# A change to a kernel

A Trainium2 kernel in Tile. Each change is traced through the code before it is run; then its result is given, and at the end why.

## The inputs

From the reference program:

~~~python
kernel_name = 'mk_recurrent_d1_jaxref_r4_bd9711'
_drawn_inputs = setup_inputs
def setup_inputs(seed: int=0):
    np.random.seed(seed)
    _w = jnp.asarray
    def _L0_attn_setup():
        import jax, jax.numpy as jnp
        import numpy as np
        BH = 32
        BW = 32
        key = jax.random.key(seed)
        k1, k2, k3, k4 = jax.random.split(key, 4)
        B, S, K, N = (2, 512, 1024, 1024)
        data = jax.random.normal(k1, (B, S, K), dtype=jnp.float32)
        weight = jax.random.normal(k2, (N, K), dtype=jnp.float32) * 0.02
        bias = jax.random.normal(k3, (N,), dtype=jnp.float32) * 0.02
        Nb, Kb = (N // BH, K // BW)
        block_on = jax.random.uniform(k4, (Nb, Kb)) < 0.3
        mask = jnp.repeat(jnp.repeat(block_on, BH, axis=0), BW, axis=1).astype(jnp.int32)
        return {'data': data, 'mask': mask, 'weight': weight, 'bias': bias}
    _L0_attn_in = _L0_attn_setup()
    def _L0_ffn_setup():
        import jax, jax.numpy as jnp
        import numpy as np
        import math
        B, S, IN, OUT = (4, 512, 1024, 1024)
        E, R, K = (8, 64, 128)
        SCALE = 64.0 / 64.0
        MULTIPLIER = 1.0
        key = jax.random.key(seed)
        ks = jax.random.split(key, 6)
        return {'x': jax.random.normal(ks[0], (B, S, IN), jnp.float32), 'W_org': jax.random.normal(ks[1], (OUT, IN), jnp.float32) * 0.02, 'lora_down': jax.random.normal(ks[2], (E, IN, R), jnp.float32) * 0.02, 'lora_up': jax.random.normal(ks[3], (E, R, OUT), jnp.float32) * 0.02, 'lora_keys': jax.random.normal(ks[4], (E, K), jnp.float32), 'Wq': jax.random.normal(ks[5], (K, IN), jnp.float32) * 0.02}
    _L0_ffn_in = _L0_ffn_setup()
    _d = {'L0_attn_data': _L0_attn_in['data'], 'L0_attn_mask': _L0_attn_in['mask'], 'L0_attn_weight': _L0_attn_in['weight'], 'L0_attn_bias': _L0_attn_in['bias'], 'L0_ffn_W_org': _L0_ffn_in['W_org'], 'L0_ffn_lora_down': _L0_ffn_in['lora_down'], 'L0_ffn_lora_up': _L0_ffn_in['lora_up'], 'L0_ffn_lora_keys': _L0_ffn_in['lora_keys'], 'L0_ffn_Wq': _L0_ffn_in['Wq']}
    _x0 = _d['L0_attn_data']
    _d['L0_attn_data'] = jax.random.normal(jax.random.fold_in(jax.random.key(seed), 1), (2, 1024, 1024), dtype=_x0.dtype)
    del _x0
    return _d
def setup_inputs(seed=0):
    import zlib
    import numpy as np
    out = dict(_drawn_inputs(seed))
    spreads = {}
    factors = {'L0_attn_bias': 8.0,
     'L0_ffn_lora_down': 8.0,
     'L0_ffn_lora_up': 8.0,
     'L0_ffn_lora_keys': 8.0,
     'L0_ffn_Wq': 8.0}
    for name, (base, spread) in spreads.items():
        noise = np.random.default_rng([zlib.crc32(name.encode()), seed]).standard_normal(out[name].shape)
        drawn = base * np.exp(spread * noise) if base else spread * noise
        out[name] = jnp.asarray(drawn.astype(out[name].dtype))
    for name, factor in factors.items():
        out[name] = (out[name] * factor).astype(out[name].dtype)
    return out
~~~

## The kernel

This version passes the check below. Parts that the changes do not touch are left out, as marked.

~~~python
import math
from contextlib import ExitStack
import concourse.bass as bass
import concourse.tile as tile
from concourse import mybir
from concourse._compat import with_exitstack
from concourse.masks import make_identity
F32 = mybir.dt.float32
F32R = mybir.dt.float32r
BF16 = mybir.dt.bfloat16
I32 = mybir.dt.int32
AF = mybir.ActivationFunctionType
ALU = mybir.AluOpType
AX = mybir.AxisListType
P = 128
B = 2
S = 1024
D = 1024
NKT = D // P
NH = 512
NQ = 256
TPB = S // P
E_, R_, KQ = 8, 64, 128
EPS = 1e-5
NWARM = 13
# ... lines 26 to 43 left out
):
    nc = tc.nc
    def open_pool(name, bufs=1, **kw):
        cm = tc.tile_pool(name=name, bufs=bufs, reuse_waits="tile", **kw)
        return cm, cm.__enter__()
    def close(*cms):
        for cm in cms:
            cm.__exit__(None, None, None)
    cpool = ctx.enter_context(tc.tile_pool(name="const", bufs=1))
    small = ctx.enter_context(tc.tile_pool(name="small", bufs=2))
    wpool = ctx.enter_context(tc.tile_pool(name="wslot", bufs=2))
    xpool = ctx.enter_context(tc.tile_pool(name="xg", bufs=2))
    natp = ctx.enter_context(tc.tile_pool(name="natf", bufs=1))
    dram = ctx.enter_context(tc.tile_pool(name="dram", bufs=1, space=bass.MemoryType.DRAM))
    late_cms = []
    for_late = lambda name, bufs: (late_cms.insert(0, open_pool(name, bufs)), late_cms[0][1])[1]
    c0pool = for_late("const0", 1)
    stash_p = for_late("stash", 8)
    stage_l = for_late("stage_l", 2)
    fold_cms = []
    for_fold = lambda name, bufs: (fold_cms.insert(0, open_pool(name, bufs, side="right")), fold_cms[0][1])[1]
    cupool = for_fold("cu", 5)
    stage = for_fold("stage", 2)
    ps_acc = ctx.enter_context(tc.tile_pool(name="ps_acc", bufs=4, space=bass.MemoryType.PSUM))
    ps_w = ctx.enter_context(tc.tile_pool(name="ps_w", bufs=2, space=bass.MemoryType.PSUM))
    ps_s = ctx.enter_context(tc.tile_pool(name="ps_s", bufs=2, space=bass.MemoryType.PSUM))
    ident = cpool.tile([P, P], F32, name="ident")
    make_identity(nc, ident)
    ones_r = c0pool.tile([P, P], F32R, name="ones_r")
    nc.vector.memset(ones_r.bitcast(F32), 1.0)
    inv_s = c0pool.tile([P, P], F32R, name="inv_s")
    nc.vector.memset(inv_s.bitcast(F32), 1.0 / S)
    mhalf = cpool.tile([P, 1], F32, name="mhalf")
    nc.vector.memset(mhalf, -0.5)
    ebase = cpool.tile([P, E_], F32, name="ebase")
    nc.vector.memset(ebase, math.e)
    misc = c0pool.tile([P, 3, NH], F32, name="misc")
    expand = misc[:, 0, :].bitcast(BF16)
    nc.vector.memset(expand, 1.0)
    ex4 = expand.rearrange("p (kb i) -> p kb i", i=32)
    nc.gpsimd.affine_select(
        out=ex4, in_=ex4, compare_op=ALU.is_ge, fill=0.0, base=0,
        pattern=[[-4, 32], [0, 32]], channel_multiplier=1,
    )
    nc.gpsimd.affine_select(
        out=ex4, in_=ex4, compare_op=ALU.is_ge, fill=0.0, base=3,
        pattern=[[4, 32], [0, 32]], channel_multiplier=-1,
    )
    pick4 = cpool.tile([P, 4], F32, name="pick4")
    nc.vector.tensor_reduce(pick4, ident.rearrange("p (a j) -> p j a", j=4), AX.X, ALU.add)
    keys_sb = c0pool.tile([P, E_], F32, name="keys_sb")
    bias_bc = c0pool.tile([P, D], F32, name="bias_bc")
    wq_sb = misc[:, 1:3, :].rearrange("p h n -> p (h n)")
    m_sb = cpool.tile([P, NKT, 32], F32, name="m_sb")
    rstd = cpool.tile([P, B * TPB], F32, name="rstd")
    bias_t = cpool.tile([P, NKT], F32, name="bias_t")
    mr1 = cpool.tile([P, 2, TPB], F32, name="mr1")
    xlate = [cupool.tile([P, D], F32, name="xlate", tag="cu") for _ in range(4)]
    acc = [cupool.tile([P, D], F32, name="acc0", tag="cu")]
    xg = {}
    means = {}
    raw = natp.tile([P, 7, 4, P], F32, name="raw")
    raw_flat = raw.rearrange("p a j n -> p (a j n)")
    turns = [0]
    def nat_tile(dt=F32):
        k = turns[0] % 3
        turns[0] += 1
        v = raw_flat[:, k * D : (k + 1) * D]
        return v if dt == F32 else v.bitcast(dt)
    stat = {}
    def bn(t, xn, h):
        if t not in stat:
            stat[t] = small.tile([P, 2, 6], F32, name="st", bufs=4)
        nc.vector.bn_stats(stat[t][:, h, :], xn[:, h * NH : (h + 1) * NH])
    def rstd_of(t):
        mv = small.tile([P, 2], F32, name="mv", bufs=10)
        nc.vector.bn_aggr(mv, stat[t])
        ve = small.tile([P, 1], F32, name="ve", bufs=3)
        nc.vector.tensor_scalar(ve, mv[:, 1:2], EPS, None, ALU.add)
        nc.gpsimd.tensor_tensor(rstd[:, t : t + 1], ve, mhalf, ALU.pow)
        means[t] = mv[:, 0:1]
    def shift_of(t):
        mr = small.tile([P, 1], F32, name="mr", bufs=3)
        nc.vector.tensor_scalar(mr, means[t], rstd[:, t : t + 1], -1.0, ALU.mult, ALU.mult)
        stat[t] = mr
    def norm(t, src, dst):
        nc.scalar.activation(dst, src, AF.Identity, bias=stat[t], scale=rstd[:, t : t + 1])
    def nat_stats(i):
        t = TPB + i
        xn = nat_tile()
        nc.sync.dma_start(xn, x[t * P : (t + 1) * P, :])
        bn(t, xn, 0)
        bn(t, xn, 1)
        mv = small.tile([P, 2], F32, name="mv", bufs=10)
        nc.vector.bn_aggr(mv, stat[t])
        ve = small.tile([P, 1], F32, name="ve", bufs=3)
        nc.vector.tensor_scalar(ve, mv[:, 1:2], EPS, None, ALU.add)
        nc.gpsimd.tensor_tensor(mr1[:, 1, i : i + 1], ve, mhalf, ALU.pow)
        nc.vector.tensor_copy(mr1[:, 0, i : i + 1], mv[:, 0:1])
    def act_stats(i):
# ... lines 144 to 146 left out
        sm = small.tile([P, 2], F32, name="sm2")
        nc.scalar.activation(xn, xn, AF.Copy, accum_out=sm[:, 0:1])
        neg = small.tile([P, 1], F32, name="neg1")
        nc.vector.tensor_scalar(neg, sm[:, 0:1], -1.0 / D, None, ALU.mult)
        nc.vector.tensor_scalar(mr1[:, 0, i : i + 1], sm[:, 0:1], 1.0 / D, None, ALU.mult)
        nc.scalar.activation(xn, xn, AF.Square, bias=neg, accum_out=sm[:, 1:2])
        ve = small.tile([P, 1], F32, name="ve", bufs=3)
        nc.vector.tensor_scalar(ve, sm[:, 1:2], 1.0 / D, EPS, ALU.mult, ALU.add)
        nc.gpsimd.tensor_tensor(mr1[:, 1, i : i + 1], ve, mhalf, ALU.pow)
    def group(b, g):
        if (b, g) not in xg:
            xg[(b, g)] = xpool.tile([P, NKT, 2, NH], F32R, name="xgrp", tag="xg")
        return xg[(b, g)]
    turned = {}
    def turn(key, src_cols):
        pool, tag = ((ps_s, "ps_s"), (ps_w, "psw"))[len(turned) % 2]
        pt = pool.tile([P, 4, P], F32, name="pt", tag=tag)
        for k in range(4):
            nc.tensor.transpose(pt[:, k, :], src_cols(k), ident)
        turned[key] = pt
    mean_ps = {}
    staged = {}
    def spread_means(b, g):
        ps = ps_s.tile([P, 4, P], F32, name="mean_ps", tag="ps_s")
        for j in range(4):
            nc.tensor.transpose(ps[:, j, :], means[b * TPB + 4 * g + j].to_broadcast([P, P]), ident)
        ps = ps.rearrange("p j t -> p (j t)")
        mean_ps[(b, g)] = ps
    def xprep(b, g, kt):
        dst = group(b, g)
        t0 = b * S + g * NH
        st = stage.tile([P, NH], F32, name="xt", tag="st", bufs=6)
        nc.sync.dma_start(st, xT[kt * P : (kt + 1) * P, t0 : t0 + NH])
        nc.vector.tensor_tensor(st, st, mean_ps[(b, g)], ALU.subtract)
        nc.scalar.copy(dst[:, kt, 0, :], st)
        staged[("x", g, kt)] = st
    def xprep_lo(b, g, kt, eng=nc.vector):
        st = staged.pop(("x", g, kt))
        dst = group(b, g)
        eng.tensor_tensor(dst[:, kt, 1, :], st, dst[:, kt, 0, :].bitcast(F32), ALU.subtract)
    def xpreps(b, g, kts):
        for kt in kts:
            xprep(b, g, kt)
        for kt in kts:
            xprep_lo(b, g, kt)
    msum = {}
    spread = {}
    def mask_sum(qr, c, mt, eng, part=0):
        if qr not in msum:
            msum[qr] = small.tile([P, 2, 2], F32, name="s2")
        o = msum[qr][:, part, c : c + 1]
        if eng is nc.scalar:
            nc.scalar.activation(mt.bitcast(F32), mt, AF.Copy, accum_out=o)
        else:
            nc.vector.tensor_reduce(o, mt, AX.X, ALU.add)
    def mask_join(qr):
        m = msum[qr]
        nc.vector.tensor_tensor(m[:, 0, 1:2], m[:, 0, 1:2], m[:, 1, 1:2], ALU.add)
    def mask_spread(qr):
        r4 = small.tile([P, 2, 4], BF16, name="r4")
        nc.vector.scalar_tensor_tensor(
            r4, msum[qr][:, 0, :].unsqueeze(2).to_broadcast([P, 2, 4]), 0.0,
            pick4.unsqueeze(1).to_broadcast([P, 2, 4]), ALU.is_gt, ALU.mult,
        )
        spread[qr] = r4
    def mask_apply_mm(qr):
        r4 = spread[qr]
        mp = ps_s.tile([P, NKT, 8], F32, name="mp", tag="ps_s")
        for kt in range(NKT):
            nc.tensor.matmul(
                mp[:, kt, :], lhsT=expand[:, kt * P : (kt + 1) * P],
                rhs=r4.rearrange("p a b -> p (a b)"), start=True, stop=True,
            )
        spread[qr] = mp
    def mask_apply_cp(qr):
        nc.vector.tensor_copy(m_sb[:, :, 8 * qr : 8 * (qr + 1)], spread[qr])
    def mask_part(qr, c, mt=None):
        if mt is None:
            mt = nat_tile(I32)
        else:
            mt = stage_l.tile([P, D], I32, name="mt", tag="ac", bufs=1)
        nc.sync.dma_start(mt, mask[2 * qr + c])
        mask_sum(qr, c, mt, nc.scalar)
        if c == 1:
            mask_spread(qr)
            mask_apply_mm(qr)
            mask_apply_cp(qr)
    def new_slot():
        return wpool.tile([P, NKT, 2, NH], F32R, name="slot", tag="w")
    def s_mul(dst, h, kt):
        st = stage.tile([P, NH], F32, name="ws", tag="st", bufs=6)
        nc.sync.dma_start(st, wT[kt * P : (kt + 1) * P, h * NH : (h + 1) * NH])
        v = st.rearrange("p (b i) -> p b i", i=32)
        nc.vector.tensor_tensor(
            v, v, m_sb[:, kt, 16 * h : 16 * (h + 1)].unsqueeze(2).to_broadcast([P, 16, 32]), ALU.mult
        )
        nc.scalar.copy(dst[:, kt, 0, :], st)
        staged[("s", h, kt)] = st
    def s_lo(dst, h, kt):
        st = staged.pop(("s", h, kt))
        nc.vector.tensor_tensor(dst[:, kt, 1, :], st, dst[:, kt, 0, :].bitcast(F32), ALU.subtract)
    csel = {}
    def coeffs(b):
        def sums():
            xs = xsum
            rows = []
            for h in range(2):
                ps = ps_s.tile([P, 4, P], F32, name="xrow", tag="ps_s")
                for k in range(4):
                    nc.tensor.transpose(ps[:, k, :], xs[:, 4 * h + k : 4 * h + k + 1].to_broadcast([P, P]), ident)
                rows.append(ps.rearrange("p k i -> p (k i)"))
            csel[b] = rows
        def halves():
            hi = cupool.tile([P, 2, NH], F32R, name="mh", tag="cu")
            lo = cupool.tile([P, 2, NH], F32R, name="ml", tag="cu")
            for h in range(2):
                v = acc[b][:, h * NH : (h + 1) * NH]
                nc.scalar.copy(hi[:, h, :], v)
                nc.vector.tensor_tensor(lo[:, h, :], v, hi[:, h, :].bitcast(F32), ALU.subtract)
            csel[b] = hi, lo
        def query():
            qh = small.tile([P, 2], F32, name="qh")
            for h in range(2):
                if b == 0:
                    hi, lo = csel[b]
                    mp = ps_s.tile([P, NH], F32, name="mxp", tag="ps_s")
                    nc.tensor.matmul(mp, lhsT=inv_s, rhs=hi[:, h, :], start=True, stop=False)
                    nc.tensor.matmul(mp, lhsT=inv_s, rhs=lo[:, h, :], start=False, stop=True)
                else:
                    mp = csel[b][h]
                junk = stage_l.tile([P, NH], F32, name="junk", tag="g", bufs=2)
                nc.vector.scalar_tensor_tensor(
                    junk, mp, 1.0, wq_sb[:, h * NH : (h + 1) * NH], ALU.mult, ALU.mult, accum_out=qh[:, h : h + 1]
                )
            qb = small.tile([P, P], F32, name="qb", bufs=1)
            nc.vector.tensor_tensor(
                qb, qh[:, 0:1].to_broadcast([P, P]), qh[:, 1:2].to_broadcast([P, P]), ALU.add
            )
            csel[b] = qb
        def scores():
            sp = ps_s.tile([P, E_], F32, name="sp", tag="ps_s")
            nc.tensor.matmul(sp, lhsT=csel[b], rhs=keys_sb, start=True, stop=True)
            sc = small.tile([P, E_], F32, name="sc")
            nc.vector.tensor_scalar(sc, sp, (1.0 if b == 0 else 1.0 / S) / math.sqrt(KQ), None, ALU.mult)
            mx = small.tile([P, 1], F32, name="mx")
            nc.vector.tensor_reduce(mx, sc, AX.X, ALU.max)
            nc.vector.tensor_scalar(sc, sc, mx, None, ALU.subtract)
            ex = small.tile([P, E_], F32, name="ex")
            nc.gpsimd.tensor_tensor(ex, ebase, sc, ALU.pow)
            csel[b] = ex
        def soft():
            ex = csel[b]
            sm = small.tile([P, 1], F32, name="sm")
            nc.vector.tensor_reduce(sm, ex, AX.X, ALU.add)
            rs = small.tile([P, 1], F32, name="rs")
            nc.vector.reciprocal(rs, sm)
            c = small.tile([P, 4], F32, name="c")
            e2 = ex.rearrange("p (j two) -> p two j", two=2)
            for h in range(2):
                q = slice(64 * h, 64 * (h + 1))
                nc.vector.tensor_scalar(c[q, :], e2[q, h, :], rs[q, :], None, ALU.mult)
            csel[b] = c
        return (halves if b == 0 else sums), query, scores, soft
    cu = {}
    def scale_up(b, h, homes=()):
        cu[(b, h)] = []
        for c in range(4):
            t = cupool.tile([P, 2, NH], F32R, name="cut", tag="cu")
            st = homes[c] if c < len(homes) else stage.tile([P, NH], F32, name="us", tag="st", bufs=6)
# ... lines 316 to 319 left out
            nc.vector.scalar_tensor_tensor(
                t[:, 1, :], st, s, hi.bitcast(F32), ALU.mult, ALU.subtract
            )
            cu[(b, h)].append(t)
    def y_prep(b, h, kt):
        ds = stage.tile([P, 4, P], F32, name="ds", tag="st", bufs=6)
        nc.sync.dma_start(ds, down[kt])
        ws = stage.tile([P, NH], F32, name="wo", tag="st", bufs=6)
        nc.sync.dma_start(ws, worgT[kt * P : (kt + 1) * P, h * NH : (h + 1) * NH])
        dhi = stage.tile([P, 4, P], F32R, name="dhi", bufs=2)
        dlo = stage.tile([P, 4, P], F32R, name="dlo", bufs=2)
        nc.scalar.copy(dhi, ds)
        nc.vector.tensor_tensor(dlo, ds, dhi.bitcast(F32), ALU.subtract)
        staged[(b, h, kt)] = dhi, dlo, ws
    def y_mul(b, h, kt):
        dhi, dlo, ws = staged[(b, h, kt)]
        u = cu[(b, h)]
        ps = ps_w.tile([P, NH], F32, name="psw", tag="psw")
        for c in range(4):
            nc.tensor.matmul(ps, lhsT=dhi[:, c, :], rhs=u[c][:, 0, :], start=c == 0, stop=False)
            nc.tensor.matmul(ps, lhsT=dhi[:, c, :], rhs=u[c][:, 1, :], start=False, stop=False)
            nc.tensor.matmul(ps, lhsT=dlo[:, c, :], rhs=u[c][:, 0, :], start=False, stop=c == 3)
        staged[(b, h, kt)] = ps, ws
    def y_sum(b, h, kt):
        ps, ws = staged[(b, h, kt)]
        nc.vector.tensor_tensor(ws, ws, ps, ALU.add)
    def y_hi(dst, b, h, kt):
        nc.scalar.copy(dst[:, kt, 0, :], staged[(b, h, kt)][1])
    def y_add(dst, b, h, kt):
        y_sum(b, h, kt)
        y_hi(dst, b, h, kt)
    def y_lo(dst, b, h, kt):
        ps, ws = staged.pop((b, h, kt))
        nc.vector.tensor_tensor(dst[:, kt, 1, :], ws, dst[:, kt, 0, :].bitcast(F32), ALU.subtract)
    def y_fin(dst, b, h, kt):
        y_add(dst, b, h, kt)
        y_lo(dst, b, h, kt)
    stash = {}
    def open_gemm(b, i, w, c0=0, n=NH):
        ps = ps_acc.tile([P, NH], F32, name="acc_ps", tag="acc_ps")[:, :n]
        g, j = divmod(i, 4)
        xs = xg[(b, g)]
        cols = slice(j * P, (j + 1) * P)
        wc = slice(c0, c0 + n)
        def part(k0, k1, between=None):
            for kt in range(k0, k1):
                nc.tensor.matmul(ps, lhsT=xs[:, kt, 0, cols], rhs=w[:, kt, 0, wc], start=kt == 0, stop=False)
                if between:
                    between(kt)
                nc.tensor.matmul(ps, lhsT=xs[:, kt, 0, cols], rhs=w[:, kt, 1, wc], start=False, stop=False)
                nc.tensor.matmul(ps, lhsT=xs[:, kt, 1, cols], rhs=w[:, kt, 0, wc], start=False, stop=kt == NKT - 1)
        return ps, part
    def gemm(b, i, w, c0=0, n=NH):
        ps, part = open_gemm(b, i, w, c0, n)
        part(0, NKT)
        return ps
    def s_evac(o, ps, b, i, c0, n):
        if b == 0 and i < 4:
            nc.vector.tensor_tensor(o, ps, bias_bc[:, c0 : c0 + n], ALU.add)
        else:
            t = b * TPB + i
            nc.vector.scalar_tensor_tensor(
                o, ps, rstd[:, t : t + 1], bias_bc[:, c0 : c0 + n], ALU.mult, ALU.add
            )
    def y_evac(o, ps, b, i):
        t = b * TPB + i
        nc.scalar.activation(o, ps, AF.Silu, scale=1.0 if t < 4 else rstd[:, t : t + 1])
    def quarter_evac(i, qr, ps):
        if qr == 0:
            stash[(0, 0, i)] = stash_p.tile([P, NH], F32, name="stash", tag="stash")
        c0 = qr * NQ
        s_evac(stash[(0, 0, i)][:, c0 : c0 + NQ], ps, 0, i, c0, NQ)
    def tile_evac(kind, b, h, i, ps):
        mine = stash_p.tile([P, NH], F32, name="stash", tag="stash")
        if kind == "s":
            s_evac(mine, ps, b, i, h * NH, NH)
        else:
            y_evac(mine, ps, b, i)
        stash[(b, h, i)] = mine
    def final_evac(kind, b, h, i, ps):
        mine = stage_l.tile([P, NH], F32, name="mine", tag="g", bufs=2)
        if kind == "s":
            s_evac(mine, ps, b, i, h * NH, NH)
        else:
            y_evac(mine, ps, b, i)
        res = stash[(b, h, i)]
        nc.vector.tensor_tensor(res, res, mine, ALU.mult)
        t = b * TPB + i
        at = slice(t * P, (t + 1) * P), slice(h * NH, (h + 1) * NH)
        nc.gpsimd.dma_start(res, x[at], accum_op=ALU.add)
        out_stores.append((out[at], res))
    late_stores = []
    def store_late():
        while late_stores:
            nc.scalar.dma_start(*late_stores.pop(0))
    out_stores = []
    def store_out(keep=0, eng=nc.scalar):
        while len(out_stores) > keep:
            eng.dma_start(*out_stores.pop(0))
    sum_stores = []
    def store_sums():
        while sum_stores:
            nc.gpsimd.dma_start(*sum_stores.pop(0))
    split_at = {}
    pending = []
    def flush():
        while pending:
            pending.pop(0)()
    def phase(kind, b, h, w, final, jobs):
        for i in range(TPB):
            flush()
            if (b, h, i) in split_at:
                ps, part = open_gemm(b, i, w)
                part(0, 4)
                split_at[(b, h, i)]()
                part(4, NKT)
            else:
                ps = gemm(b, i, w)
            if final:
                pending.append(J(final_evac, kind, b, h, i, ps))
            else:
                pending.append(J(tile_evac, kind, b, h, i, ps))
            for job in jobs(i):
                job()
    J = lambda f, *a: (lambda: f(*a))
    s0 = new_slot()
    ramp = wpool.tile([P, 4, 2, D], F32, name="ramp", tag="w")
    mh = [ramp[:, q, :, :].bitcast(I32) for q in range(2)]
    wh = [ramp[:, 2 + q, :, :].rearrange("p a (k n) -> p (a k) n", n=NQ) for q in range(2)]
    xr = [acc[0]] + [nat_tile() for _ in range(3)]
    xr += xlate
    g0 = group(0, 0)
    sums = {}
    squares = {}
    def x_load(i, parts=1):
        n = D // parts
        for h in range(parts):
            nc.sync.dma_start(xr[i][:, h * n : (h + 1) * n], x[i * P : (i + 1) * P, h * n : (h + 1) * n])
    def mask_load(q):
        for c in range(2):
            nc.sync.dma_start(mh[q][:, c, :], mask[2 * q + c])
    def w_load(q, k0):
        nc.sync.dma_start(
            wh[q][:, k0 : k0 + 4, :],
            wT[k0 * P : (k0 + 4) * P, q * NQ : (q + 1) * NQ].rearrange("(k p) n -> p k n", p=P),
        )
    def w_mul(q, k0, eng, n=2):
        v = wh[q][:, k0 : k0 + n, :].rearrange("p k (b i) -> p k b i", i=32)
        eng.tensor_tensor(
            v, v, m_sb[:, k0 : k0 + n, 8 * q : 8 * (q + 1)].unsqueeze(3).to_broadcast([P, n, 8, 32]), ALU.mult
        )
    def w_hi(q, k0, n=2):
        nc.scalar.copy(s0[:, k0 : k0 + n, 0, q * NQ : (q + 1) * NQ], wh[q][:, k0 : k0 + n, :])
    def w_lo(q, k0, eng=nc.vector, n=2):
        c = slice(q * NQ, (q + 1) * NQ)
        eng.tensor_tensor(
            s0[:, k0 : k0 + n, 1, c], wh[q][:, k0 : k0 + n, :], s0[:, k0 : k0 + n, 0, c].bitcast(F32), ALU.subtract
        )
    def x_turn(i, h):
        turn((i, h), lambda k: xr[i][:, (4 * h + k) * P : (4 * h + k + 1) * P])
    def x_hi(i, h):
        nc.scalar.copy(g0[:, 4 * h : 4 * h + 4, 0, i * P : (i + 1) * P], turned[(i, h)])
    def x_lo(i, h):
        c = slice(i * P, (i + 1) * P)
        nc.vector.tensor_tensor(
            g0[:, 4 * h : 4 * h + 4, 1, c], turned[(i, h)], g0[:, 4 * h : 4 * h + 4, 0, c].bitcast(F32), ALU.subtract
        )
    def x_stats(i, h):
        bn(i, xr[i], h)
    def mean_sum(i):
        sums[i] = small.tile([P, 1], F32, name="sum")
        nc.scalar.activation(xr[i], xr[i], AF.Copy, accum_out=sums[i])
    def mean_of(i):
        m = small.tile([P, 1], F32, name="mean")
        nc.vector.tensor_scalar(m, sums[i], 1.0 / D, None, ALU.mult)
        means[i] = m
    def square_sum(i, h):
        if h == 0:
            squares[i] = small.tile([P, 4], F32, name="sq")
            neg = small.tile([P, 1], F32, name="neg")
            nc.vector.tensor_scalar(neg, means[i], -1.0, None, ALU.mult)
            stat[i] = neg
        junk = stage_l.tile([P, NH], F32, name="junk", tag="g", bufs=2)
        for q in range(2):
            c = slice(h * NH + q * NQ, h * NH + (q + 1) * NQ)
            nc.scalar.activation(
                junk[:, :NQ], xr[i][:, c], AF.Square, bias=stat[i], accum_out=squares[i][:, 2 * h + q : 2 * h + q + 1]
            )
    def rstd_from(i):
        ve = small.tile([P, 1], F32, name="ve", bufs=3)
        nc.vector.tensor_reduce(ve, squares[i], AX.X, ALU.add)
        nc.vector.tensor_scalar(ve, ve, 1.0 / D, EPS, ALU.mult, ALU.add)
        nc.gpsimd.tensor_tensor(rstd[:, i : i + 1], ve, mhalf, ALU.pow)
    def x_norm(i):
        norm(i, xr[i], xr[i])
    def x_norm_half(i, h):
        v = xr[i][:, h * NH : (h + 1) * NH]
        norm(i, v, v)
    def add_acc(i, eng, h=None):
        c = slice(0, D) if h is None else slice(h * NH, (h + 1) * NH)
        eng.tensor_tensor(acc[0][:, c], acc[0][:, c], xr[i][:, c], ALU.add)
    with tc.manual_schedule(engines={mybir.EngineType.PE, mybir.EngineType.DVE, mybir.EngineType.Activation, mybir.EngineType.Pool}):
        x_load(0, 2)
# ... lines 523 to 534 left out
        nc.sync.dma_start(wq_sb, wq)
        nc.sync.dma_start(keys_sb, keysT)
        nc.sync.dma_start(bias_t, biasT)
        warm = ps_acc.tile([P, 4, P], F32, name="warm", tag="acc_ps")
        def warm_up(n):
            for _ in range(n):
                nc.tensor.matmul(
                    warm, lhsT=ones_r, rhs=ones_r.unsqueeze(1).to_broadcast([P, 4, P]), start=True, stop=True
                )
        warm_up(NWARM)
        x_stats(0, 0)
        x_stats(0, 1)
        rstd_of(0)
        shift_of(0)
        x_norm_half(0, 0)
        x_norm_half(0, 1)
        x_turn(0, 0)
        x_turn(0, 1)
        warm_up(NWARM2)
        x_stats(1, 0)
        x_stats(1, 1)
        rstd_of(1)
        mask_sum(0, 0, mh[0][:, 0, :], nc.vector)
        x_hi(0, 0)
        mask_sum(0, 1, mh[0][:, 1, NH:], nc.scalar, 1)
        mask_sum(0, 1, mh[0][:, 1, :NH], nc.vector)
        mask_join(0)
        mask_spread(0)
        shift_of(1)
        mask_apply_mm(0)
        warm_up(3)
        mask_apply_cp(0)
        x_hi(0, 1)
        x_norm_half(1, 0)
        w_mul(0, 0, nc.vector, 1)
        w_mul(0, 1, nc.vector, 1)
        w_mul(0, 2, nc.gpsimd)
        x_lo(0, 0)
        x_turn(1, 0)
        warm_up(4)
        w_hi(0, 0, 1)
        w_hi(0, 1, 1)
        w_lo(0, 0, nc.vector, 1)
        w_lo(0, 1, nc.vector, 1)
        w_hi(0, 2)
        p0, t0 = open_gemm(0, 0, s0, 0, NQ)
        p1, t1 = open_gemm(0, 1, s0, 0, NQ)
        keep_busy = lambda kt: warm_up((3, 2, 4, 0)[kt])
        t0(0, 2, keep_busy)
        w_lo(0, 2)
        t0(2, 4, keep_busy)
        x_hi(1, 0)
        x_lo(1, 0)
        w_mul(0, 4, nc.gpsimd)
        w_mul(0, 6, nc.gpsimd)
        w_hi(0, 4)
        x_norm_half(1, 1)
        w_hi(0, 6)
        w_lo(0, 4, nc.gpsimd)
        w_lo(0, 6, nc.gpsimd)
        t1(0, 2)
        x_turn(1, 1)
        t1(2, 4)
        x_lo(0, 1)
        x_hi(1, 1)
        x_stats(2, 0)
        x_stats(2, 1)
        rstd_of(2)
        mask_sum(1, 0, mh[1][:, 0, :], nc.scalar)
        t0(4, 8)
        x_lo(1, 1)
        shift_of(2)
        add_acc(1, nc.gpsimd)
        x_norm_half(2, 0)
        x_norm_half(2, 1)
        x_stats(3, 0)
        x_stats(3, 1)
        t1(4, 7)
        x_turn(2, 0)
        t1(7, 8)
        x_hi(2, 0)
        x_turn(2, 1)
        rstd_of(3)
        x_lo(2, 0)
        x_hi(2, 1)
        shift_of(3)
        add_acc(2, nc.gpsimd)
        x_norm_half(3, 0)
        x_norm_half(3, 1)
        x_lo(2, 1)
        mask_sum(1, 1, mh[1][:, 1, :], nc.vector)
        mask_spread(1)
        p2, t2 = open_gemm(0, 2, s0, 0, NQ)
        t2(0, 4)
        x_turn(3, 0)
        t2(4, 6)
        x_hi(3, 0)
        mask_apply_mm(1)
        t2(6, 8)
        x_turn(3, 1)
        x_lo(3, 0)
        x_hi(3, 1)
        mask_apply_cp(1)
        for k0 in range(0, 8, 2):
            w_mul(1, k0, nc.vector if k0 < 4 else nc.gpsimd)
        x_lo(3, 1)
        p3, t3 = open_gemm(0, 3, s0, 0, NQ)
        t3(0, 8)
        for k0 in range(0, 8, 2):
            w_hi(1, k0)
        mean_sum(6)
        mean_sum(7)
        w_lo(1, 0)
        quarter_evac(0, 0, p0)
        w_lo(1, 2)
        w_lo(1, 4, nc.gpsimd)
        w_lo(1, 6, nc.gpsimd)
        x_stats(4, 0)
        x_stats(4, 1)
        x_stats(5, 0)
        rstd_of(4)
        quarter_evac(1, 0, p1)
        x_stats(5, 1)
        q0, u0 = open_gemm(0, 0, s0, NQ, NQ)
        u0(0, 8)
        shift_of(4)
        x_norm(4)
        rstd_of(5)
        mean_of(6)
        mean_of(7)
        q1, u1 = open_gemm(0, 1, s0, NQ, NQ)
        u1(0, 3)
        spread_means(0, 1)
        u1(3, 8)
        add_acc(3, nc.gpsimd)
        quarter_evac(2, 0, p2)
        shift_of(5)
        xprep(0, 1, 0)
        xprep(0, 1, 1)
        x_norm(5)
        xprep_lo(0, 1, 0)
        quarter_evac(3, 0, p3)
        q2, u2 = open_gemm(0, 2, s0, NQ, NQ)
        u2(0, 8)
        q3, u3 = open_gemm(0, 3, s0, NQ, NQ)
        u3(0, 8)
        for kt in range(2, 6):
            xprep(0, 1, kt)
            xprep_lo(0, 1, kt - 1, nc.gpsimd if kt == 4 else nc.vector)
            if kt == 4:
                quarter_evac(0, 1, q0)
            square_sum(6 + (kt - 2) // 2, kt % 2)
        xprep(0, 1, 6)
        xprep_lo(0, 1, 5, nc.gpsimd)
        xprep(0, 1, 7)
        xprep_lo(0, 1, 6)
# ... lines 691 to 693 left out
        rstd_from(7)
        q4, u4 = open_gemm(0, 4, s0)
        u4(0, 8)
        shift_of(6)
        shift_of(7)
        x_norm(6)
        x_norm(7)
        add_acc(4, nc.vector)
        quarter_evac(2, 1, q2)
        add_acc(5, nc.vector)
        quarter_evac(3, 1, q3)
        add_acc(6, nc.vector)
        for h in range(2):
            add_acc(7, nc.vector, h)
        halves, query, scores, soft = coeffs(0)
        halves()
        y00 = new_slot()
        q5, u5 = open_gemm(0, 5, s0)
        u5(0, 8)
        q6, u6 = open_gemm(0, 6, s0)
        u6(0, 4)
        query()
# ... lines 716 to 724 left out
        tile_evac("s", 0, 0, 6, q6)
        q7, u7 = open_gemm(0, 7, s0)
        u7(0, 8)
        for k in range(NKT):
            y_mul(0, 0, k)
            if k == 0:
                tile_evac("s", 0, 0, 7, q7)
            y_sum(0, 0, k)
            if k + 2 < NKT:
                y_prep(0, 0, k + 2)
            y_hi(y00, 0, 0, k)
# ... lines 736 to 738 left out
        def mix_jobs(dst, b, h, i):
            if i == 0:
                y_prep(b, h, 0)
            if i + 1 < NKT:
                y_prep(b, h, i + 1)
            y_mul(b, h, i)
            if i + 1 < NKT:
                pending.insert(0, J(y_add, dst, b, h, i))
                pending.append(J(y_lo, dst, b, h, i))
            else:
                pending.insert(0, J(y_fin, dst, b, h, i))
        y01 = new_slot()
# ... lines 751 to 775 left out
        xv = dram.tile([4, P, 7, NH], F32, name="xv")
        yu = dram.tile([4, P, 4, 4, P], F32, name="yu")
        xsum = small.tile([P, NKT], F32, name="xsum", bufs=1)
        rows = {}
        rows_d = dram.tile([2 * TPB, P], F32, name="rows_d")
        def spread_stats():
            ps = ps_s.tile([2 * TPB, P], F32, name="row_ps", tag="ps_s")
            nc.tensor.transpose(ps, mr1.rearrange("p w t -> p (w t)"), ident)
            flat = small.tile([2 * TPB, P], F32, name="flat", bufs=1)
            nc.scalar.copy(flat, ps)
            nc.gpsimd.dma_start(rows_d, flat)
            for w, what in enumerate(("mean", "rstd")):
                t = nat_tile()
                src = rows_d[w * TPB : (w + 1) * TPB, :].rearrange("t p -> (t p)")
                nc.gpsimd.dma_start(t, src.partition_broadcast(P))
                rows[what] = t.rearrange("p (g n) -> p g n", g=2)
        wide = {}
        def wide_load(j, half):
            if half == 0:
                pair = lambda n: cupool.tile([P, 2, NH], F32, name=n, tag="cu")
                if j == 0:
                    tt = [stash_p.tile([P, NH], F32, name="tt", tag="stash") for _ in range(2)]
                    wide[0] = pair("ac"), tt, nat_tile().rearrange("p (g n) -> p g n", g=2)
                elif j == 1:
                    wide[1] = stage_l.tile([P, 2, NH], F32, name="ac", tag="ac", bufs=1), None, None
                elif j == 2:
                    tt = pair("tt")
                    wide[2] = wide[0][0], [tt[:, 0], tt[:, 1]], wide[0][2]
                else:
                    wide[3] = wide[1]
            elif j == 1:
                bd, tt = (cupool.tile([P, 2, NH], F32, name=n, tag="cu") for n in ("bd", "tt"))
# ... lines 808 to 811 left out
        def wide_norm(j, half):
            t = wide[j][2 * half]
            nc.vector.tensor_tensor(t, t, rows["mean"], ALU.subtract)
            nc.vector.scalar_tensor_tensor(
                t, t, 1.0, rows["rstd"], ALU.mult, ALU.mult, accum_out=xsum[:, j + 4 * half : j + 4 * half + 1]
            )
        def sub(o, a, b):
            nc.vector.tensor_tensor(o, a, b, ALU.subtract)
        def fresh():
            return stage.tile([P, NH], F32, name="xt", tag="st", bufs=6)
        def wide_a(j):
            wide_norm(j, 0)
        def wide_b(j):
            wide_norm(j, 1)
            ac, (t1, t2), bd = wide[j]
            sub(t1, ac[:, 1], ac[:, 0])
            sub(t2, bd[:, 1], t1)
            sub(ac[:, 1], bd[:, 1], ac[:, 1])
            t4 = stash_p.tile([P, NH], F32, name="t4", tag="stash") if j == 0 else fresh()
            sub(t4, bd[:, 0], t2)
            sum_stores.append((xv[j, :, 0:2, :], ac))
            sum_stores.append((xv[j, :, 2:4, :], bd))
            for k, t in ((4, t1), (5, t2), (6, t4)):
                sum_stores.append((xv[j, :, k, :], t))
            store_sums()
# ... lines 837 to 862 left out
        phase("y", 0, 1, y01, False, jobs_c)
        folds = [(h, kt) for h in range(2) for kt in range(NKT)]
        def fold(n):
            h, kt = folds[n]
# ... lines 867 to 876 left out
            ))
            if n == NKT - 1:
                homes = [misc[:, (len(spare) + k) % 3, :] for k in range(3)]
                spare.extend(homes)
                scale_up(1, 1, homes)
        xw = {}
        XV = (0, 2, 3, 4, 5, 1, 6)
        def fill(j, m, pool=None, at=None):
            if j not in xw:
                home, tag = ((wpool, "w"), (xpool, "xg"), (xpool, "xg"), (wpool, "w"))[j]
                xw[j] = home.tile([P, 7, 2, NH], F32R, name="xw", tag=tag)
            if at is not None:
                st = at
            elif pool is None:
                st = misc[:, len(spare) % 3, :]
                spare.append(m)
            else:
                st = pool.tile([P, NH], F32, name="xs")
            nc.sync.dma_start(st, xv[j, :, XV[m], :])
            nc.scalar.copy(xw[j][:, m, 0, :], st)
            nc.vector.tensor_tensor(xw[j][:, m, 1, :], st, xw[j][:, m, 0, :].bitcast(F32), ALU.subtract)
        spare = []
        ORDER_X = (0, 3, 4, 1, 5, 2, 6)
        def s_tile(i):
            store_out()
            flush()
            ps = gemm(0, i, s1)
            pending.append(J(final_evac, "s", 0, 1, i, ps))
# ... lines 905 to 907 left out
        def unit_load(u, i):
            kind, p = units[u]
            src = wu[p] if kind == "s" else yu[p].rearrange("p a j n -> p (a j n)")
            c = slice(2 * i * NH, 2 * (i + 1) * NH)
            nc.sync.dma_start(raw_flat[:, c], src[:, c])
        def unit_mask(u, i):
            kind, p = units[u]
            if kind == "y":
                return
            v = raw[:, 2 * i : 2 * i + 2].rearrange("p a j (b n) -> p (a j) b n", n=32)
            c0 = 4 * (p + 4 * i)
            nc.vector.tensor_tensor(
                v, v, m_sb[:, :, c0 : c0 + 4].unsqueeze(3).to_broadcast([P, NKT, 4, 32]), ALU.mult
            )
        def unit_sum(i):
            o, a, b, op = (
                (4, 2, 3, ALU.add), (5, 4, 0, ALU.subtract), (6, 1, 5, ALU.subtract), (2, 0, 2, ALU.subtract)
            )[i]
            nc.vector.tensor_tensor(raw[:, o], raw[:, a], raw[:, b], op)
        def unit_split(u, a, b):
            if u not in ow:
                ow[u] = opools[u % 2].tile([P, 7, 2, 4, P], F32R, name="ow")
            o = ow[u]
            nc.scalar.copy(o[:, a:b, 0], raw[:, a:b])
            nc.vector.tensor_tensor(o[:, a:b, 1], raw[:, a:b], o[:, a:b, 0].bitcast(F32), ALU.subtract)
        def unit_jobs(u):
            if u >= len(units):
                return [[] for _ in range(7)]
            ahead = [J(unit_load, u + 1, i) for i in range(2)] if u + 1 < len(units) else []
            return [
                [],
# ... lines 939 to 950 left out
        def fills(j, n):
            for _ in range(n):
                fill(j, ORDER_X[filled[j]])
                filled[j] += 1
# ... lines 955 to 984 left out
        def out_tile(u, i, t, ps, cols=None):
# ... lines 986 to 988 left out
            if u % 2 == 0:
                g = pools_b1["gate"].tile([P, NH], F32, name="gate")
                if kind == "s":
                    nc.scalar.activation(g, ps, AF.Identity, bias=bias)
                else:
                    nc.scalar.activation(g, ps, AF.Silu)
                gates[(p, i, t)] = g
                return
            if cols is not None:
                g, res = gates[(p, i, t)][:, cols], held[(i, t)][:, cols]
                nc.vector.scalar_tensor_tensor(g, ps, bias, g, ALU.add, ALU.mult)
                nc.vector.tensor_tensor(res, res, g, ALU.add)
                c0 = t * NH + cols.start
                nc.sync.dma_start(out[S + n * P : S + (n + 1) * P, c0 : c0 + NQ], res)
                return
            g = gates.pop((p, i, t))
            res = held.pop((i, t), None)
            if kind == "s":
                nc.vector.scalar_tensor_tensor(g, ps, bias, g, ALU.add, ALU.mult)
            else:
                y = pools_b1["tmp"].tile([P, NH], F32, name="yt", tag="yt", bufs=1)
                nc.scalar.activation(y, ps, AF.Silu)
                nc.vector.tensor_tensor(g, g, y, ALU.mult)
            if res is None:
                nc.gpsimd.dma_start(g, xT[n * P : (n + 1) * P, S + t * NH : S + (t + 1) * NH], accum_op=ALU.add)
                res = g
            else:
                nc.vector.tensor_tensor(res, res, g, ALU.add)
            nc.sync.dma_start(out[S + n * P : S + (n + 1) * P, t * NH : (t + 1) * NH], res)
        def res_load(u, i, t):
            if u == len(units) - 1:
                n = units[u][1] + 4 * i
                res = pools_b1["tmp"].tile([P, NH], F32, name="rest", tag="rest", bufs=3)
                nc.sync.dma_start(res, xT[n * P : (n + 1) * P, S + t * NH : S + (t + 1) * NH])
                held[(i, t)] = res
        def product(u, a, m, ps, start, js=range(4), cols=slice(0, NH)):
            o = ow[u]
            for j in js:
                for k, (wl, xl) in enumerate(((0, 0), (0, 1), (1, 0))):
                    nc.tensor.matmul(
                        ps, lhsT=o[:, a, wl, j, :], rhs=xw[j][:, m, xl, cols],
                        start=start and j == 0 and k == 0, stop=j == 3 and k == 2, skip_group_check=True,
                    )
        def snap(ps, tag):
            t = pools_b1["tmp2"].tile([P, NH], F32, name=tag, tag=tag, bufs=1)
            nc.scalar.copy(t, ps)
            return t
        def quad(u, ahead, behind=()):
            def after(k):
                for job in behind[k : k + 1]:
                    for f in job:
                        f()
            def slot(k):
                for job in ahead[k]:
                    job()
            pa = ps_acc.tile([P, NH], F32, name="acc_ps", tag="acc_ps")
            if u == 0:
                py = ps_s.tile([P, NH], F32, name="py", tag="ps_s")
                product(u, 0, 0, pa, True, (0, 1))
                product(u, 4, 3, py, True, (0, 1))
                product(u, 0, 0, pa, True, (2, 3))
            else:
                product(u, 0, 0, pa, True)
            pb = ps_acc.tile([P, NH], F32, name="acc_ps", tag="acc_ps")
            nc.scalar.copy(pb, pa)
            after(0)
            slot(0)
            if u == 0:
                product(u, 4, 3, py, True, (2, 3))
            else:
                py = ps_s.tile([P, NH], F32, name="py", tag="ps_s")
# ... lines 1060 to 1076 left out
            if u == len(units) - 1:
                halves = [(c, ps_acc.tile([P, NH], F32, name="acc_ps", tag="acc_ps")[:, :NQ])
                          for c in (slice(0, NQ), slice(NQ, NH))]
                for c, pc in halves:
                    nc.scalar.copy(pc, pb[:, c])
            else:
                nc.scalar.copy(pa, pb)
            nc.vector.tensor_tensor(pb, pb, s5, ALU.add)
            slot(4)
# ... lines 1086 to 1118 left out
_ORDER = ["x", "xT", "mask", "wT", "bias", "worgT", "down", "up", "keysT", "wq", "wu", "biasT"]
# ... lines 1120 to 1141 left out
def kernel(**inputs):
# ... lines 1143 to 1148 left out
    for name in _ORDER:
        v = np.ascontiguousarray(laid[name])
        arrays[f"in_{name}_dram"] = v
        args.append(
            nc.dram_tensor(f"in_{name}_dram", v.shape, mybir.dt.from_np(v.dtype), kind="ExternalInput").ap()
        )
    args.append(nc.dram_tensor("out_0_dram", (B * S, D), F32, kind="ExternalOutput").ap())
# ... lines 1156 to 1160 left out
SCRATCH = 1024
~~~

## The check

Each version is built for the chip and then run in the instruction-level simulator with its race detector on. The run must end, and the outputs must be finite and agree with the reference within bounds. A version can fail by a data race, a semaphore race, a deadlock, NaN or inf, wrong values, a read of memory that it has not written, or a refusal by the build. The simulator fills memory that was never written with NaN and refuses most reads of bytes that still belong to an earlier tile. Tile gives a tile its slot at its first write; tiles of one tag take their slots in the order in which the code first writes them, while other ready work may be reordered; a deadlock over slots is found when the kernel is built.

## Change 1, to the kernel above

~~~diff
--- before.py
+++ after.py
@@ -218,8 +218,8 @@
                 rhs=r4.rearrange("p a b -> p (a b)"), start=True, stop=True,
             )
         spread[qr] = mp
-    def mask_apply_cp(qr):
-        nc.vector.tensor_copy(m_sb[:, :, 8 * qr : 8 * (qr + 1)], spread[qr])
+    def mask_apply_cp(qr, k0=0, k1=NKT, copy=nc.vector.tensor_copy):
+        copy(m_sb[:, k0:k1, 8 * qr : 8 * (qr + 1)], spread[qr][:, k0:k1, :])
     def mask_part(qr, c, mt=None):
         if mt is None:
             mt = nat_tile(I32)
@@ -465,9 +465,8 @@
         )
     def w_mul(q, k0, eng, n=2):
         v = wh[q][:, k0 : k0 + n, :].rearrange("p k (b i) -> p k b i", i=32)
-        eng.tensor_tensor(
-            v, v, m_sb[:, k0 : k0 + n, 8 * q : 8 * (q + 1)].unsqueeze(3).to_broadcast([P, n, 8, 32]), ALU.mult
-        )
+        m = m_sb[:, k0 : k0 + n, 8 * q : 8 * (q + 1)] if eng is nc.gpsimd else spread[q][:, k0 : k0 + n, :]
+        eng.tensor_tensor(v, v, m.unsqueeze(3).to_broadcast([P, n, 8, 32]), ALU.mult)
     def w_hi(q, k0, n=2):
         nc.scalar.copy(s0[:, k0 : k0 + n, 0, q * NQ : (q + 1) * NQ], wh[q][:, k0 : k0 + n, :])
     def w_lo(q, k0, eng=nc.vector, n=2):
@@ -562,48 +561,51 @@
         mask_spread(0)
         shift_of(1)
         mask_apply_mm(0)
-        warm_up(3)
-        mask_apply_cp(0)
+        warm_up(4)
         x_hi(0, 1)
-        x_norm_half(1, 0)
+        mask_apply_cp(0, 0, 4, nc.scalar.copy)
         w_mul(0, 0, nc.vector, 1)
         w_mul(0, 1, nc.vector, 1)
         w_mul(0, 2, nc.gpsimd)
-        x_lo(0, 0)
-        x_turn(1, 0)
-        warm_up(4)
         w_hi(0, 0, 1)
         w_hi(0, 1, 1)
-        w_lo(0, 0, nc.vector, 1)
-        w_lo(0, 1, nc.vector, 1)
+        x_lo(0, 0)
+        x_norm_half(1, 0)
         w_hi(0, 2)
         p0, t0 = open_gemm(0, 0, s0, 0, NQ)
         p1, t1 = open_gemm(0, 1, s0, 0, NQ)
-        keep_busy = lambda kt: warm_up((3, 2, 4, 0)[kt])
-        t0(0, 2, keep_busy)
+        keep_busy = lambda kt: warm_up((4, 2, 2, 0)[kt])
+        t0(0, 1, keep_busy)
+        w_lo(0, 0, nc.vector, 1)
+        w_lo(0, 1, nc.vector, 1)
+        t0(1, 2, keep_busy)
+        x_turn(1, 0)
+        x_hi(1, 0)
+        mask_apply_cp(0, 4, 8, nc.scalar.copy)
         w_lo(0, 2)
         t0(2, 4, keep_busy)
-        x_hi(1, 0)
         x_lo(1, 0)
-        w_mul(0, 4, nc.gpsimd)
+        w_mul(0, 4, nc.vector)
         w_mul(0, 6, nc.gpsimd)
+        x_norm_half(1, 1)
         w_hi(0, 4)
-        x_norm_half(1, 1)
+        t1(0, 3)
+        x_turn(1, 1)
+        x_lo(0, 1)
         w_hi(0, 6)
-        w_lo(0, 4, nc.gpsimd)
+        w_lo(0, 4)
+        x_hi(1, 1)
+        t1(3, 4)
+        warm_up(2)
+        t0(4, 6)
         w_lo(0, 6, nc.gpsimd)
-        t1(0, 2)
-        x_turn(1, 1)
-        t1(2, 4)
-        x_lo(0, 1)
-        x_hi(1, 1)
         x_stats(2, 0)
         x_stats(2, 1)
         rstd_of(2)
-        mask_sum(1, 0, mh[1][:, 0, :], nc.scalar)
-        t0(4, 8)
+        t0(6, 8)
         x_lo(1, 1)
         shift_of(2)
+        mask_sum(1, 0, mh[1][:, 0, :], nc.scalar)
         add_acc(1, nc.gpsimd)
         x_norm_half(2, 0)
         x_norm_half(2, 1)
@@ -615,40 +617,45 @@
         x_hi(2, 0)
         x_turn(2, 1)
         rstd_of(3)
+        mask_sum(1, 1, mh[1][:, 1, :], nc.vector)
+        mask_spread(1)
         x_lo(2, 0)
         x_hi(2, 1)
         shift_of(3)
-        add_acc(2, nc.gpsimd)
+        p2, t2 = open_gemm(0, 2, s0, 0, NQ)
+        t2(0, 2)
+        mask_apply_mm(1)
+        mask_apply_cp(1, copy=nc.scalar.copy)
+        t2(2, 4)
         x_norm_half(3, 0)
         x_norm_half(3, 1)
         x_lo(2, 1)
-        mask_sum(1, 1, mh[1][:, 1, :], nc.vector)
-        mask_spread(1)
-        p2, t2 = open_gemm(0, 2, s0, 0, NQ)
-        t2(0, 4)
+        w_mul(1, 4, nc.gpsimd)
+        w_mul(1, 6, nc.gpsimd)
+        w_mul(1, 0, nc.vector)
         x_turn(3, 0)
-        t2(4, 6)
         x_hi(3, 0)
-        mask_apply_mm(1)
-        t2(6, 8)
+        t2(4, 8)
+        w_mul(1, 2, nc.vector)
+        w_hi(1, 0)
+        x_lo(3, 0)
         x_turn(3, 1)
-        x_lo(3, 0)
         x_hi(3, 1)
-        mask_apply_cp(1)
-        for k0 in range(0, 8, 2):
-            w_mul(1, k0, nc.vector if k0 < 4 else nc.gpsimd)
+        w_hi(1, 2)
+        p3, t3 = open_gemm(0, 3, s0, 0, NQ)
+        t3(0, 4)
         x_lo(3, 1)
-        p3, t3 = open_gemm(0, 3, s0, 0, NQ)
-        t3(0, 8)
-        for k0 in range(0, 8, 2):
-            w_hi(1, k0)
-        mean_sum(6)
-        mean_sum(7)
+        w_hi(1, 4)
+        w_hi(1, 6)
+        t3(4, 8)
         w_lo(1, 0)
         quarter_evac(0, 0, p0)
         w_lo(1, 2)
-        w_lo(1, 4, nc.gpsimd)
-        w_lo(1, 6, nc.gpsimd)
+        add_acc(2, nc.gpsimd)
+        mean_sum(6)
+        mean_sum(7)
+        w_lo(1, 4)
+        w_lo(1, 6)
         x_stats(4, 0)
         x_stats(4, 1)
         x_stats(5, 0)
~~~

### Trace

1. The hunks in order.
 - `mask_apply_cp` gains a `k0:k1` range and a `copy` argument. It reads `spread[qr]` (PSUM, tag `ps_s`) and writes `m_sb[:, k0:k1, 8*qr:8*qr+8]`.
 - `w_mul`: GpSimd still takes its mask from `m_sb`. Any other engine now reads `spread[q]`, the PSUM tile `mp`.
 - Third hunk, first quarter: warm-up counts, `mask_apply_cp(0, 0, 4)` and `(0, 4, 8)` on ScalarE, and the order of `x_lo`, `x_norm_half`, `x_turn`, `w_lo`, `t0`, `t1`. `t0(0, 2)` becomes `t0(0, 1)` and `t0(1, 2)`; `t0(4, 8)` is split too. It touches `s0`, `g0`, banks `warm`, `p0`, `p1`, and tags `ps_s` and `psw`.
 - Fourth hunk, second quarter: mask 1 work moves up, `p2`, `t2`, `p3`, `t3` are re-split, `add_acc(2)` and `mean_sum` move, and `w_lo(1, 4)` and `w_lo(1, 6)` go to VectorE.

2. Operands of the new `w_mul`. On VectorE `v` is SBUF fp32 `[P, n, 8, 32]` and `m` is PSUM fp32 `[P, n, 8]` broadcast over 32. The Trainium skill's PSUM page allows one tensor input from PSUM per VectorE instruction, and there is exactly one. GpSimd may not touch PSUM; `if eng is nc.gpsimd` sends it to `m_sb`. The ScalarE copy is fp32 PSUM to fp32 SBUF, `[P, 4, 8]` on both sides for q=0. All are legal.

3. Who writes `mp` and `m_sb` before these reads? `mask_apply_mm(0)` loops kt 0..7 and writes `mp[:, kt, :]`, so all 64 columns are filled, and `spread[0]` is then `mp`. `w_mul(0, 2, nc.gpsimd)` reads `m_sb[:, 2:4, 0:8]`, after `mask_apply_cp(0, 0, 4, nc.scalar.copy)`. `w_mul(0, 6, nc.gpsimd)` reads 6:8, after `mask_apply_cp(0, 4, 8, ...)`. For q=1, `mask_apply_cp(1, copy=nc.scalar.copy)` fills all eight rows before `w_mul(1, 4)` and `w_mul(1, 6)`. Every `m_sb` column still gets written.

4. Can ScalarE and VectorE collide in the bank of `mp`? Both read it: `mask_apply_cp(0, 4, 8)` against `w_mul(0, 1)` and `w_mul(0, 4)`. Tile serializes same-bank pairs of two engines within a tensor, in the traced order. Ordered.

5. Slots of `ps_s`, two buffers, by first write: turn(0,0) A, mp0 B, turn(1,0) A, turn(2,0) A, mp1 B, turn(3,0) A, then `mean_ps` B.
 - turn(1,0) needs `x_hi(0, 0)` and `x_lo(0, 0)`; both now precede `x_turn(1, 0)`.
 - turn(2,0) needs `x_lo(1, 0)`; it is earlier.
 - mp1 needs the last reader of mp0, `w_mul(0, 4, nc.vector)`, and turn(3,0) needs `x_lo(2, 0)`; both are earlier.
 - `mean_ps` needs `w_mul(1, 2, nc.vector)`, which comes before `spread_means(0, 1)`.
 
 For `psw`: turn(2,1) needs `x_lo(0, 1)`, and turn(3,1) needs `x_lo(1, 1)`; both are earlier. No cycle appears.

6. Slots of `acc_ps`, four buffers: warm, p0, p1, p2, then p3 takes the slot of warm. The last use of warm is `warm_up(2)` after `t1(3, 4)`, and `p3` is first written in `t3(0, 4)`, far later. `q0` takes the slot of `p0` after `quarter_evac(0, 0, p0)`. This closes as well.

7. Now the operands of `t0` in the first quarter, one kt at a time. `p0, t0 = open_gemm(0, 0, s0, 0, NQ)` gives `w = s0`, `wc = 0:256`, `cols = 0:128`. The call `t0(0, 1, keep_busy)` runs `part` with kt = 0 alone:
 - `nc.tensor.matmul(ps, lhsT=xs[:, 0, 0, cols], rhs=w[:, 0, 0, wc], start=True, ...)`, reading the hi half written by `w_hi(0, 0, 1)`, which is earlier;
 - `between(0)`, four warm-up matmuls into `warm`;
 - `rhs=w[:, 0, 1, wc]`, reading `s0[:, 0, 1, 0:256]`;
 - `lhsT=xs[:, 0, 1, cols]`, reading the lo half of x, written by `x_lo(0, 0)`, which is earlier.

 Question: who has written `s0[:, 0, 1, 0:256]` by then? The writer of that range is `w_lo(0, 0, nc.vector, 1)`, through `s0[:, k0 : k0 + n, 1, c]` with k0=0, n=1 and c=0:256.

8. In the code before, `w_lo(0, 0, nc.vector, 1)` and `w_lo(0, 1, nc.vector, 1)` stood above `t0(0, 2, keep_busy)`. After the change the sequence is `t0(0, 1, keep_busy)`, then `w_lo(0, 0, nc.vector, 1)`, then `w_lo(0, 1, nc.vector, 1)`, then `t0(1, 2, keep_busy)`. The write is therefore traced after the read. Tile derives its dependencies from the traced access history, so the pair becomes write-after-read: `w_lo(0, 0)` waits for the matmul. Nothing makes the matmul wait for `w_lo`, and `manual_schedule` names both PE and DVE. The warm-up matmuls in `between` only spend time and carry no dependency on `w_lo`.

9. Could those bytes hold something valid anyway? `s0 = new_slot()` is the first tile of `wpool`, and `ramp` takes the other slot. Until then the printed writes to `s0` are `w_hi(0, 0, 1)`, `w_hi(0, 1, 1)` and `w_hi(0, 2)`, all at index 0 of the hi/lo dimension. Lines 523 to 534 are left out and sit before the mask is known; the printed code shows no fill of `s0` there. The lo row for kt=0 is thus never written, and it is NaN-filled. The second matmul of kt 0 reads it and would add NaN into `p0`, which `quarter_evac(0, 0, p0)` carries into the stash.

10. The remaining gemm parts, briefly.
 - `t0(1, 2)` follows `w_lo(0, 1)`; `t0(2, 4)` follows `w_lo(0, 2)`, n=2.
 - `t1(0, 3)` and `t1(3, 4)` follow `x_hi(1, 0)` and `x_lo(1, 0)`.
 - `t0(4, 6)` follows `w_lo(0, 4)` and `x_lo(0, 1)`; `t0(6, 8)` follows `w_lo(0, 6, nc.gpsimd)`.
 - `t2(0, 2)` and `t2(2, 4)` follow `x_lo(2, 0)`; `t2(4, 8)` follows `x_lo(2, 1)`.
 - `t3(0, 4)` follows `x_lo(3, 0)`; `t3(4, 8)` follows `x_lo(3, 1)`.
 - `u0(0, 8)` follows `w_lo(1, 6)`.

 Only kt=0 of `t0` is out of order.

11. The moved statistics. `mask_sum(1, 0, ...)` on ScalarE still precedes `mask_sum(1, 1, ...)` and `mask_spread(1)`, so both columns of `msum[1]` are written. `add_acc(2)` moves below `x_norm_half(3, 1)` but stays above `add_acc(3)`, so the order of the sum is kept.

12. Weighing. Slots, banks and PSUM operands hold. One fault is certain on every schedule: the lo-half matmul of `t0(0, 1, keep_busy)` reads `s0[:, 0, 1, 0:256]` before any write. It is not a race, since Tile orders the pair, in the wrong direction. NaN in `p0` is its consequence, so the read of unwritten memory is met first. The forecast is a failure by that read, with NaN as the next most likely label.

Verdict before the run: it reads memory that it has not written, or goes out of bounds (chance of passing: 3 in 100).

### Result

The version read memory that it had not written, or went out of bounds.

~~~text
RuntimeError: Attempt to read data for sbuf tensor slot_127 (id: 25) accessed memory that's uninitialized
~~~

## Trying a fix

Steps 7 to 9 found this fault: `slot_127` carries the name that `new_slot` gives, and `s0` is that tile, read uninitialized at `s0[:, 0, 1, 0:256]`. The repair must trace `w_lo(0, 0, nc.vector, 1)` before `t0(0, 1, keep_busy)`; `w_lo(0, 1, nc.vector, 1)` can stay.

~~~diff
--- before.py
+++ after.py
@@ -576,6 +576,6 @@
         p1, t1 = open_gemm(0, 1, s0, 0, NQ)
         keep_busy = lambda kt: warm_up((4, 2, 2, 0)[kt])
+        w_lo(0, 0, nc.vector, 1)
         t0(0, 1, keep_busy)
-        w_lo(0, 0, nc.vector, 1)
         w_lo(0, 1, nc.vector, 1)
         t0(1, 2, keep_busy)
~~~

The write of the lo row for kt 0 now precedes its read, so Tile makes the matmul wait for it. Its inputs, `w_mul(0, 0, nc.vector, 1)` and `w_hi(0, 0, 1)`, stand earlier still, so no new cycle arises. No tile is added. The other gemm parts follow their writers in the printed code. What remains is a second fault hidden by the early stop, perhaps in the mask reads from PSUM, which look sound. Chance of passing: 88 in 100.

The patched version passed the check.

The run confirms that moving one write is enough in the simulator; the patched version was not run on a chip. The patch cures the fault: the lo matmul of kt 0 now waits for its data. It gives up only the traced order that was at fault, and the split into `t0(0, 1, keep_busy)` and `t0(1, 2, keep_busy)` stays. The try's "must" is too strong: only the second matmul of kt 0 reads those bytes, so by the code `between(0)` could also hold the call. The pass does not prove each hunk alone.

## Why change 1 failed

The rule comes from the code: a matmul may read only bytes whose write is traced above it, since Tile makes a later write wait for the read. Before the change, both `w_lo` calls stood above `t0(0, 2, keep_busy)`, and that protected these lines.

By the code a chip would be harmed: the product for kt = 0 would use whatever those bytes held, and `p0` would take a wrong sum (not run).

The trace in hindsight. Steps 7 and 8 decided it and hold. Step 9 rested partly on left-out lines 523 to 534; the message and the repair settle that they do not fill the lo half that kt 0 reads. Its words "never written" hold only up to that read: `w_lo(0, 0, nc.vector, 1)` writes the row after it. The NaN in `p0` of step 9 was not seen, because the read was refused first. Steps 2 to 6, 10 and 11 found the PSUM operands, slots and other gemm parts sound; the patched version keeps those lines, and its pass agrees for the simulator. The trace named no second fault.

To carry over. When a gemm is split and its parts are moved among the preparation calls, list for each kt every operand half that the part reads, and check that its writer is traced above the matmul that reads it; Tile orders a later write after the read and does not supply the data.
